# A change to a kernel

A Trainium2 kernel in raw Bass. Each change is traced through the code before it is run; then its result is given, and at the end why.

## The inputs

From the reference program:

~~~python
kernel_name = 'mk_gnn_ffn_d4_gnn_r8_fc1d30'
~~~

The reference program's inputs, by name, type and shape:

~~~text
x: float32 [512, 512]
src: int32 [8704]
dst: int32 [8704]
edge_attr_2: float32 [8704, 2]
edge_weight: float32 [8704]
L0_gnn_Wq: float32 [512, 512]
L0_gnn_bq: float32 [512]
L0_gnn_Wk: float32 [512, 512]
L0_gnn_bk: float32 [512]
L0_gnn_Wv: float32 [512, 512]
L0_gnn_bv: float32 [512]
L0_gnn_Wo: float32 [512, 512]
L0_gnn_bo: float32 [512]
L0_ffn_ln1_g: float32 [512]
L0_ffn_ln1_b: float32 [512]
L0_ffn_Wq: float32 [512, 512]
L0_ffn_bq: float32 [512]
L0_ffn_Wk: float32 [512, 512]
L0_ffn_bk: float32 [512]
L0_ffn_Wv: float32 [512, 512]
L0_ffn_bv: float32 [512]
L0_ffn_Wo: float32 [512, 512]
L0_ffn_bo: float32 [512]
L0_ffn_gate_W: float32 [512, 8]
L0_ffn_gate_b: float32 [8]
L0_ffn_W1: float32 [8, 512, 2048]
L0_ffn_b1: float32 [8, 2048]
L0_ffn_W2: float32 [8, 2048, 512]
L0_ffn_b2: float32 [8, 512]
L1_gnn_Wl: float32 [3, 512, 512]
L1_gnn_bl: float32 [3, 512]
L1_gnn_Wr: float32 [3, 512, 512]
L1_gnn_br: float32 [3, 512]
L1_gnn_We: float32 [3, 2, 512]
L1_gnn_att: float32 [3, 512]
L1_gnn_b_out: float32 [3, 512]
L1_gnn_gamma: float32 [3, 512]
L1_gnn_beta: float32 [3, 512]
L1_ffn_ln_g: float32 [512]
L1_ffn_ln_b: float32 [512]
L1_ffn_attn_w: float32 [512, 512]
L1_ffn_attn_b: float32 [512]
L1_ffn_gate_w: float32 [8, 512]
L1_ffn_fc1_w: float32 [8, 2048, 512]
L1_ffn_fc1_b: float32 [8, 2048]
L1_ffn_fc2_w: float32 [8, 512, 2048]
L1_ffn_fc2_b: float32 [8, 512]
L1_ffn_next_w: float32 [512, 512]
L1_ffn_next_b: float32 [512]
L2_gnn_weight: float32 [512, 512]
L2_gnn_bias: float32 [512]
L2_ffn_gate_w: float32 [512, 16]
L2_ffn_w1: float32 [16, 512, 256]
L2_ffn_b1: float32 [16, 256]
L2_ffn_w2: float32 [16, 256, 512]
L2_ffn_b2: float32 [16, 512]
L2_ffn_sw1: float32 [512, 256]
L2_ffn_sb1: float32 [256]
L2_ffn_sw2: float32 [256, 512]
L2_ffn_sb2: float32 [512]
L3_gnn_gate_W: float32 [512, 4]
L3_gnn_gate_b: float32 [4]
L3_gnn_Wl: float32 [4, 2, 512, 512]
L3_gnn_bl: float32 [4, 2, 512]
L3_gnn_Wr: float32 [4, 2, 512, 512]
L3_ffn_router_w: float32 [8, 512]
L3_ffn_w_gate: float32 [8, 512, 1024]
L3_ffn_w_up: float32 [8, 512, 1024]
L3_ffn_w_down: float32 [8, 1024, 512]
~~~

## The kernel

This version passes the check below. Parts that the changes do not touch are left out, as marked.

~~~python
from contextlib import ExitStack
import concourse.bass as bass
import numpy as np
from concourse import mybir
F32 = mybir.dt.float32
F16 = mybir.dt.float16
BF16 = mybir.dt.bfloat16
I32 = mybir.dt.int32
U32 = mybir.dt.uint32
F32R = mybir.dt.float32r
ALU = mybir.AluOpType
ACT = mybir.ActivationFunctionType
AX = mybir.AxisListType
P = 128
N = 512
D = 512
T = N // P
# ... lines 18 to 24 left out
EXPERTS = 8
NEG = -1e30
EPS = 1e-5
FAR = 2.0 ** 50
DEEP = 8
FAR_AHEAD = 16
ROW = D + 16
QUAD = 4
# ... lines 33 to 38 left out
        self.sem, self.base = sem, 0
    def at(self, n):
        return self.base + n
# ... lines 42 to 44 left out
class Chain:
    def __init__(self, eng, ticker):
        self.eng, self.t, self.n, self.loop = eng, ticker, 0, 0
    def link(self, ins):
        self.n += 1
        ins.then_inc(self.t.sem, 1)
        self.eng.wait_ge(self.t.sem, self.t.at(self.n) + self.loop)
    def close(self, total=None):
        self.t.base += self.n if total is None else total
def later(step, first):
    return not isinstance(step, int) or step >= first
# ... lines 56 to 59 left out
def sb(c, k, name, shape, dt=F32, side=None):
    k.uid += 1
    return c.enter_context(k.nc.sbuf_tensor(f"{name}_{k.uid}", shape, dt, side=side))
def signals(c, k, *names):
    new = len(names) - len(k.unused)
    own = [k.unused.pop() for _ in names[max(new, 0):]]
    for n in names[len(own):]:
        k.uid += 1
        own.append(Ticker(k.c.enter_context(k.nc.semaphore(f"{n}_{k.uid}"))))
    c.callback(k.unused.extend, own)
    return own
def done(*pairs):
    for ticker, n in pairs:
        ticker.base += n
# ... lines 74 to 109 left out
class EdgeSort:
# ... lines 111 to 124 left out
        self.slot_f, self.own = sb(c, k, "slot_f", [P, ET]), sb(c, k, "own", [P, EW * WORD])
        self.word = sb(c, k, "word", [P, EW])
    def vector(self, v):
        k, dst, ge, m, rank = self.k, self.dst, self.ge, self.m, self.rank
        off, n_b, tiles, end, slot_f, own = self.off, self.n_b, self.tiles, self.end, self.slot_f, self.own
        ch = Chain(v, k.dve_step)
# ... lines 131 to 185 left out
    def tensor(self, pe):
        k = self.k
        pe.wait_ge(k.counted.sem, k.counted.at(1))
        pe.matmul(k.ps[:, 7, 0:T], k.before[:], self.tot[:], start=True, stop=True)
        pe.matmul(k.ps[:, 7, T:2 * T], k.ones[:], self.tot[:], start=True, stop=True).then_inc(k.ranked.sem, 1)
# ... lines 191 to 210 left out
def split3(v, ch, parts, value, rest):
    ch.link(v.tensor_copy(parts[0], value))
    ch.link(v.tensor_tensor(rest, value, parts[0], ALU.subtract))
    ch.link(v.tensor_copy(parts[1], rest))
    ch.link(v.tensor_tensor(rest, rest, parts[1], ALU.subtract))
# ... lines 216 to 218 left out
        m = pe.matmul(k.ps[:, b, :], k.zero16[:, 0:P], k.zero16[:], start=True, stop=True)
    return m
class Adjacency:
# ... lines 222 to 232 stand in the diff
            parts = sb(c, k, "parts", [P, ET, 7], BF16)
            rest = sb(c, k, "rest", [P, ET, 2])
            oh_s, oh_d = [[sb(c, k, n, [P, N], BF16) for _ in range(self.AHEAD)] for n in ("oh_s", "oh_d")]
            stats, mv = sb(c, k, "stats", [P, T, 6]), sb(c, k, "mv", [P, T, 2])
            rstd = sb(c, k, "rstd", [P, T])
            with k.nc.Block() as block:
# ... lines 239 to 247 left out
                def _(v):
# ... lines 249 to 254 left out
                    def norm(i):
# ... lines 256 to 264 left out
                        elif n == T:
                            for t in range(T):
                                m = v.bn_aggr(mv[:, t, :], stats[:, t, :])
                            m.then_inc(self.stats.sem, 1)
                        elif n == T + 2:
                            v.wait_ge(self.root.sem, self.root.at(1))
                            ch.link(v.reciprocal(rstd[:], rstd[:]))
                        elif T + 3 <= n < 2 * T + 3:
                            t = n - T - 3
                            v.tensor_scalar(k.N[:, t, :], k.X[:, t, :], mv[:, t, 0:1], rstd[:, t:t + 1],
                                            ALU.subtract, ALU.mult).then_inc(self.normed.sem, 1)
                    for i in range(ET):
                        u = i % self.AHEAD
                        if i >= self.AHEAD:
                            v.wait_ge(k.mm.sem, k.mm.at(i - self.AHEAD + 1))
                        v.tensor_scalar(oh_s[u][:], k.ramp[:], k.drawn_src[:, i:i + 1], None, ALU.is_equal)
                        v.tensor_scalar(oh_d[u][:], k.ramp[:], k.drawn_dst[:, i:i + 1], None,
                                        ALU.is_equal).then_inc(k.ready.sem, 1)
# ... lines 283 to 285 left out
                def _(a):
                    a.wait_ge(self.stats.sem, self.stats.at(1))
                    a.activation(rstd[:], mv[:, :, 1], ACT.Sqrt, bias=k.eps[:, 0:1]).then_inc(self.root.sem, 1)
                    for f in range(T):
                        a.wait_ge(self.turned.sem, self.turned.at(f + 1))
                        a.activation(k.NT[:, f, :], k.ps[:, 1 + f % 3, :], ACT.Copy).then_inc(self.columns.sem, 1)
                @block.tensor
                def _(pe):
                    def turn(f):
                        if f == 0:
                            pe.wait_ge(self.normed.sem, self.normed.at(T))
                        if f == 3:
                            pe.wait_ge(self.columns.sem, self.columns.at(1))
# ... lines 299 to 301 left out
                        m.then_inc(self.turned.sem, 1)
                    clear_banks(pe, k, [0])
                    for i in range(ET):
# ... lines 305 to 312 left out
                        m.then_inc(k.mm.sem, 1)
                        if i >= ET - 16 and i % 4 == 0:
                            turn((i - ET + 16) // 4)
            done((k.mm, ET), (k.ready, ET), (k.slot[4], 16), (k.stored[0], 16 + 16 * len(self.empty)), (self.stats, 1), (self.root, 1),
                 (self.normed, T), (self.turned, T), (self.columns, T))
    def scalar(self, a):
# ... lines 319 to 331 stand in the diff
        v.tensor_copy(sums[:], k.ps[:, 0, 0:8 * T].rearrange("p (t c) -> p t c", t=T)).then_inc(self.summed.sem, 1)
        v.wait_ge(self.summed.sem, self.summed.at(1))
        v.tensor_scalar(k.inv_deg[:], sum_, 1.0, None, ALU.min)
# ... lines 335 to 354 stand in the diff
        for t in range(T):
# ... lines 356 to 362 stand in the diff
    nc = k.nc
    with ExitStack() as c:
        stats = sb(c, k, "stats", [P, T, 6])
        mv = sb(c, k, "mv", [P, T, 2])
        rstd = sb(c, k, "rstd", [P, T])
        with nc.Block() as block:
            if early is not None:
# ... lines 370 to 373 left out
            def _(v):
                ch = Chain(v, k.dve_step)
# ... lines 376 to 381 left out
                v.wait_ge(k.copied.sem, k.copied.at(1))
# ... lines 383 to 398 left out
                for f in (1, 3):
                    v.wait_ge(k.mm.sem, k.mm.at(f + 1))
# ... lines 401 to 403 left out
            def _(a):
                a.wait_ge(k.ready.sem, k.ready.at(1))
                a.activation(rstd[:], mv[:, :, 1], ACT.Sqrt, bias=k.eps[:, 0:1]).then_inc(k.copied.sem, 1)
                for f in (0, 2):
                    a.wait_ge(k.mm.sem, k.mm.at(f + 1))
# ... lines 409 to 419 left out
class Norm:
    def __init__(self, k, c, x, rows, cols, gain=None, gain_loaded=None):
        self.k, self.x, self.rows, self.cols, self.gain, self.gain_loaded = k, x, rows, cols, gain, gain_loaded
        self.stats, self.root, self.normed, self.turned, self.cols_v, self.cols_a = signals(
            c, k, "norm_stats", "norm_root", "normed_rows", "norm_turned", "norm_cols_v", "norm_cols_a")
        self.st, self.mv, self.rstd = sb(c, k, "stats", [P, T, 6]), sb(c, k, "mv", [P, T, 2]), sb(c, k, "rstd", [P, T])
    def vector(self, v):
        k, x, rows, mv, rstd, gain = self.k, self.x, self.rows, self.mv, self.rstd, self.gain
        ch = Chain(v, k.dve_step)
        for t in range(T):
            last = v.bn_stats(self.st[:, t, :], x[:, t, :])
        ch.link(last)
        for t in range(T):
            last = v.bn_aggr(mv[:, t, :], self.st[:, t, :])
        last.then_inc(self.stats.sem, 1)
        v.wait_ge(self.root.sem, self.root.at(1))
        ch.link(v.reciprocal(rstd[:], rstd[:]))
        steps = [lambda t: v.tensor_scalar(rows[:, t, :], x[:, t, :], mv[:, t, 0:1], rstd[:, t:t + 1],
                                           ALU.subtract, ALU.mult)]
        if gain:
            v.wait_ge(self.gain_loaded.sem, self.gain_loaded.at(32))
            steps += [lambda t: v.tensor_tensor(rows[:, t, :], rows[:, t, :], gain[0][:], ALU.mult),
                      lambda t: v.tensor_tensor(rows[:, t, :], rows[:, t, :], gain[1][:], ALU.add)]
        for step in steps[:-1]:
            for t in range(T):
                last = step(t)
            ch.link(last)
        for t in range(T):
            steps[-1](t).then_inc(self.normed.sem, 1)
        for f in (1, 3):
            v.wait_ge(self.turned.sem, self.turned.at(f + 1))
            v.tensor_copy(self.cols[:, f, :], k.ps[:, f, :]).then_inc(self.cols_v.sem, 1)
        ch.close()
    def scalar(self, a):
        k = self.k
        a.wait_ge(self.stats.sem, self.stats.at(1))
        a.activation(self.rstd[:], self.mv[:, :, 1], ACT.Sqrt, bias=k.eps[:, 0:1]).then_inc(self.root.sem, 1)
        for f in (0, 2):
            a.wait_ge(self.turned.sem, self.turned.at(f + 1))
            a.activation(self.cols[:, f, :], k.ps[:, f, :], ACT.Copy).then_inc(self.cols_a.sem, 1)
    def tensor(self, pe):
        k = self.k
        keep_busy(pe, k, 7, 9)
        for t in range(T):
            pe.wait_ge(self.normed.sem, self.normed.at(t + 1))
            for f in range(T):
                m = pe.transpose(k.ps[:, f, t * P:(t + 1) * P], self.rows[:, t, f * P:(f + 1) * P], k.ident[:])
                if t == T - 1:
                    m.then_inc(self.turned.sem, 1)
    def wait_cols(self, eng):
        eng.wait_ge(self.cols_v.sem, self.cols_v.at(2))
        eng.wait_ge(self.cols_a.sem, self.cols_a.at(2))
    def done(self):
        done((self.stats, 1), (self.root, 1), (self.normed, T), (self.turned, T), (self.cols_v, 2), (self.cols_a, 2))
def mm_rows(pe, k, bank, cols, w, start=True, stop=True):
    for t in range(T):
        for f in range(T):
            m = pe.matmul(k.ps[:, bank + t, :], cols[:, f, t * P:(t + 1) * P], w[:, f, :],
                          start=start and f == 0, stop=stop and f == T - 1)
    return m
def mm_cols(pe, k, bank, w, cols, start=True, stop=True):
# ... lines 481 to 485 left out
def attention(k, w, mask, base, out, more=None, counts=None, edges=None):
    nc = k.nc
    PAIRS = HEADS // 2
    STEPS = T * PAIRS
    with ExitStack() as c:
        W = [sb(c, k, f"w{j}", [P, T, D]) for j in range(4)]
# ... lines 492 to 494 left out
        E = sb(c, k, "e", [P, 4, 2, N])
        PT = sb(c, k, "pt", [P, 3, 2, N])
        mn, den = sb(c, k, "mn", [P, 4, 2]), sb(c, k, "den", [P, 4, 2])
        def weights(sp):
            for dst, src in ((bq[:], w["bq"]), (bk[:], w["bk"]), (bv[:], bcast(w["bv"])), (bo[:], bcast(w["bo"]))):
                sp.dma_start(dst, src).then_inc(k.loaded.sem, 16)
            for j, m in enumerate((w["Wq"], w["Wk"], w["Wv"], w["Wo"])):
                sp.dma_start(W[j][:], rows_of(m)).then_inc(k.slot[j].sem, 16)
            if more is not None:
                more(sp)
        if counts is not None:
            counts.run(edges, weights)
        else:
            layernorm(k, k.X, k.N, k.NT, early=weights)
        with nc.Block() as block:
            @block.tensor
# ... lines 511 to 518 stand in the diff
                        m.then_inc(k.mm.sem, 1)
                def values():
                    pe.wait_ge(k.slot[2].sem, k.slot[2].at(16))
                    for t in range(T):
                        pe.wait_ge(k.maxed.sem, k.maxed.at(t + 1))
                        for f in range(T):
                            m = pe.matmul(k.ps[:, 4 + t, :], k.NT[:, f, t * P:(t + 1) * P], W[2][:, f, :],
                                          start=(f == 0), stop=(f == T - 1))
                        m.then_inc(k.mm.sem, 1)
                def scores(n):
                    p, t = n // T, n % T
                    if n < 2:
                        pe.wait_ge(k.copied.sem, k.copied.at(2 * n + 2))
                    else:
                        pe.wait_ge(k.ready.sem, k.ready.at(2 * (n - 1)))
                    if t == 0:
                        pe.wait_ge(k.copied.sem, k.copied.at(p + 1))
# ... lines 536 to 540 left out
                def turn(n):
                    for e in range(2):
                        pe.wait_ge(k.probs.sem, k.probs.at(2 * n + e + 1))
                        if n:
                            pe.wait_ge(k.turned[e].sem, k.turned[e].at(n))
# ... lines 546 to 551 left out
                def weigh(n):
                    p, t = n // T, n % T
                    for e in range(2):
                        pe.wait_ge(k.turned[e].sem, k.turned[e].at(n + 1))
                    if n == 0:
                        pe.wait_ge(k.valued.sem, k.valued.at(T))
                    if t == 0 and p >= 2:
                        pe.wait_ge(k.heads.sem, k.heads.at(p - 1))
                    for m in range(T):
                        for e in range(2):
# ... lines 562 to 565 left out
                            if m == T - 1:
                                i.then_inc(k.av.sem, 1)
                def result(f):
                    pe.wait_ge(k.heads.sem, k.heads.at(f + 1))
# ... lines 570 to 572 left out
                    for t in range(T):
                        m = pe.matmul(k.ps[:, t, :], OT[:, f, t * P:(t + 1) * P], W[3][:, f, :],
                                      start=(f == 0), stop=(f == T - 1))
                        if f == T - 1:
# ... lines 577 to 584 stand in the diff
                scores(1)
                values()
                for n in range(2, STEPS + 3):
                    if n < STEPS:
# ... lines 589 to 597 left out
            def _(v):
# ... lines 599 to 609 left out
                def norm(n):
# ... lines 611 to 620 left out
                def heads_of(p):
                    v.wait_ge(k.av.sem, k.av.at(2 * T * (p + 1)))
                    v.tensor_copy(OT[:, p, :], k.ps[:, 6 + p % 2, :]).then_inc(k.heads.sem, 1)
# ... lines 624 to 626 left out
                for t in range(T):
                    v.wait_ge(k.mm.sem, k.mm.at(t + 1))
                    v.tensor_scalar(QT[:, t, :], k.ps[:, t, :], bq[:, t:t + 1], -HD ** -0.5, ALU.add, ALU.mult
                                    ).then_inc(k.copied.sem, 1)
# ... lines 631 to 648 left out
                for t in range(T):
                    v.wait_ge(k.mm.sem, k.mm.at(3 * T + t + 1))
# ... lines 651 to 653 left out
            def _(a):
# ... lines 655 to 657 left out
                for t in range(T):
                    a.wait_ge(k.mm.sem, k.mm.at(T + t + 1))
                    a.activation(KT[:, t, :], k.ps[:, T + t, :], ACT.Identity, bias=bk[:, t:t + 1]
                                 ).then_inc(k.maxed.sem, 1)
                for n in range(STEPS + 2):
# ... lines 663 to 668 left out
                    if n >= 2:
                        if n >= 5:
                            a.wait_ge(k.av.sem, k.av.at(2 * (n - 4)))
                        for e in range(2):
                            a.wait_ge(k.tp.sem, k.tp.at(2 * (n - 2) + e + 1))
                            a.activation(PT[:, (n - 2) % 3, e, :], k.ps[:, 4 + e, :],
                                         ACT.Copy).then_inc(k.turned[e].sem, 1)
# ... lines 676 to 680 left out
class Routing:
    def __init__(self, k, c, cols, gate, bias, width, how, choices):
        self.k, self.cols, self.gate, self.bias, self.width, self.how = k, cols, gate, bias, width, how
        self.choices = choices
        self.g = sb(c, k, "gate", [P, T, width])
        self.gb = sb(c, k, "gate_b", [P, width])
# ... lines 687 to 690 left out
        self.at = sb(c, k, "at", [P, T, 8], U32)
        self.atf = sb(c, k, "atf", [P, T, 8])
        self.masks = sb(c, k, "masks", [P, T, choices, 8])
        self.wt = sb(c, k, "wt", [P, T, choices])
    def sync(self, sp):
# ... lines 696 to 712 stand in the diff
                                               self.wt)
        ch = Chain(v, k.dve_step)
        if width < 8:
            ch.link(v.memset(lg[:], NEG))
        v.wait_ge(k.gate_turned.sem, k.gate_turned.at(1))
        logits = k.ps[:, bank, 0:T * 8].rearrange("p (t e) -> p t e", t=T)[:, :, 0:width]
        if self.bias is not None:
            ch.link(v.tensor_tensor(lg[:, :, 0:width], logits, self.gb[:].unsqueeze(1).to_broadcast([P, T, width]),
                                    ALU.add))
        else:
            ch.link(v.tensor_copy(lg[:, :, 0:width], logits))
# ... lines 724 to 746 left out
        else:
            v.tensor_tensor(sm[:], top[:, :, 1], top[:, :, 0], ALU.subtract).then_inc(k.gate_ready.sem, 1)
# ... lines 749 to 753 left out
    def scalar(self, a, bank=0):
        k = self.k
        a.wait_ge(k.gate_mm.sem, k.gate_mm.at(1))
        a.activation(self.logits_at[0:self.width, :], k.ps[0:self.width, bank, :], ACT.Copy).then_inc(k.gate_rows.sem, 1)
        a.wait_ge(k.gate_ready.sem, k.gate_ready.at(1))
        if self.how != "top2":
            a.activation(self.lg[:], self.lg[:], ACT.Exp).then_inc(k.gate_exped.sem, 1)
        else:
            a.activation(self.mx[:], self.sm[:], ACT.Exp).then_inc(k.gate_exped.sem, 1)
    def done(self):
        k = self.k
        done((k.gate_loaded, 32 if self.bias is not None else 16), (k.gate_mm, 1), (k.gate_rows, 1), (k.gate_turned, 1), (k.gate_ready, 1), (k.gate_exped, 1))
class RoutedFfn:
    def __init__(self, k, c, r, norm, granules, w, hidden, gated, spread, result, beside=None, spare=None, y=None):
        self.k, self.r, self.norm, self.granules, self.w, self.gated, self.beside = k, r, norm, granules, w, gated, beside
        self.rows, self.out = norm.rows, y
        self.summed, self.last_placed, self.last_turned, self.last_cols, self.last_added = signals(
            c, k, "rows_summed", "last_placed", "last_turned", "last_cols", "last_added")
        self.kept = [Ticker(k.c.enter_context(k.nc.semaphore(f"ffn_kept{granules}_{u}"))) for u in range(2)]
        self.spread, self.result = spread[0:granules * P, :], result[0:granules * P, :]
# ... lines 774 to 781 left out
        self.b1 = None if gated else [sb(c, k, "b1", [P, HT]) for _ in range(2)]
# ... lines 783 to 797 left out
        self.own, self.own_i = sb(c, k, "own", [P, G + 2]), sb(c, k, "own_i", [P, G + 2], I32)
# ... lines 799 to 821 left out
        for at, ticker in ((0, k.ffn_first[u]), (half, k.ffn_second[u])):
# ... lines 823 to 832 left out
    def counts(self):
# ... lines 834 to 959 left out
    def scalar(self, a):
        k, quads, ins = self.k, self.quads, self.ins
        self.norm.scalar(a)
        self.r.scalar(a)
        signal = k.ffn_act if self.gated else k.ffn_hidden
        def step(g):
            u = g % 2
            if g:
                a.wait_ge(k.ffn_out.sem, k.ffn_out.at(g))
            for q in range(quads):
                a.wait_ge(k.ffn_mm.sem, k.ffn_mm.at(quads * g + q + 1))
                if self.gated:
                    if q or g:
                        a.wait_ge(k.ffn_hidden.sem, k.ffn_hidden.at(quads * g + q))
                    a.activation(self.act[:], k.ps[:, 1 + (q * 2) % 4, :], ACT.Silu).then_inc(k.ffn_act.sem, 1)
                    if q == quads - 1:
                        a.wait_ge(k.ffn_out.sem, k.ffn_out.at(g + 1))
                        if g >= 2:
                            a.wait_ge(self.kept[u].sem, self.kept[u].at(16 * (g // 2)))
                        a.activation(self.y[u], k.ps[:, 5 + u, :], ACT.Copy).then_inc(k.ffn_y.sem, 1)
                else:
                    for s in range(T):
                        i = a.activation(self.hT[:, q * T + s, :], k.ps[:, 1 + q % 4, s * P:(s + 1) * P],
                                         ACT.Gelu_apprx_tanh, bias=self.b1[u][:, q * T + s:q * T + s + 1])
                    i.then_inc(k.ffn_hidden.sem, 1)
        def after(g):
            a.wait_ge(signal.sem, signal.at(quads * g))
            if self.gated:
                a.wait_ge(k.ffn_y.sem, k.ffn_y.at(g))
            n = self.granules - g
            if n:
                a.sem_inc(signal.sem, quads * n)
                if self.gated:
                    a.sem_inc(k.ffn_y.sem, n)
        self.walk(a, step, after)
# ... lines 995 to 1002 left out
        ch = Chain(v, k.dve_step)
# ... lines 1004 to 1009 left out
        n_e, before = k.ps[:, 2, 0:EXPERTS], k.ones[:, 0:EXPERTS]
# ... lines 1011 to 1032 left out
        ch = Chain(v, k.dve_step)
# ... lines 1034 to 1102 left out
        ch = Chain(v, k.dve_step)
# ... lines 1104 to 1151 left out
        last = gp.value_load(self.own_i[0:1, G + 1:G + 2], min_val=first, max_val=G - 1)
# ... lines 1153 to 1193 left out
class Gat:
# ... lines 1195 to 1224 left out
        self.W = [spare[:, u * T * D:(u + 1) * T * D].rearrange("p (f n) -> p f n", f=T) for u in range(2)]
# ... lines 1226 to 1232 left out
        self.part, self.wc = sb(c, k, "part", [P, QUAD]), sb(c, k, "wc", [P, 2])
# ... lines 1234 to 1257 left out
    def at(self, words, i, width):
        if i < T:
            return width * i
        x, s = words[i // WORD], 2 * (i % WORD) - {P: 0, D: 2}[width]
        return (x >> s if s > 0 else x << -s if s < 0 else x) & (width * (T - 1))
# ... lines 1263 to 1347 left out
    def tensor(self, pe):
        k = self.k
        for l in range(self.LAYERS):
            if l == 0:
                for t in range(T):
                    self.turn_rows(pe, 0, t)
                pe.wait_ge(self.dst_out.sem, self.dst_out.at(1))
                pe.transpose(k.psb[0:EA, 7, 0:P], self.dstb, k.identb[:]).then_inc(self.dst_turned.sem, 1)
            self.rows(pe, l)
            self.edge_products(pe, l)
            self.adjacency(pe, l, self.maxima(pe, l))
            self.aggregate(pe, l)
# ... lines 1360 to 1399 left out
    def edge_products(self, pe, l):
# ... lines 1401 to 1405 left out
        for quad in range(0, EA, QUAD):
# ... lines 1407 to 1417 left out
            for i in range(quad, quad + QUAD):
                if i < T:
                    pe.wait_ge(self.xr_parts.sem, self.xr_parts.at(T * l + i + 1))
                bank = k.ps[:, (i + T) % DEEP, :]
# ... lines 1422 to 1556 left out
        a.activation(low, total, ACT.Copy, scale=-1.0 / D)
        a.activation(mean, total, ACT.Copy, scale=1.0 / D).then_inc(self.x_stats.sem, 1)
# ... lines 1559 to 1561 left out
        a.activation(var, square, ACT.Copy, scale=1.0 / D).then_inc(self.x_stats.sem, 1)
# ... lines 1563 to 1576 left out
    def vector(self, v):
        k = self.k
        self.ch = ch = Chain(v, k.dve_step)
        for t in range(T):
            ch.link(v.bn_stats(self.st[:, t, :], k.X[:, t, :]))
            v.bn_aggr(self.mv[:, t, :], self.st[:, t, :]).then_inc(self.stats.sem, 1)
            if t:
                self.normalise(v, 0, t - 1, k.X)
        self.normalise(v, 0, T - 1, k.X)
        self.edges.unpack(v, ch)
        v.tensor_copy(self.dstb, k.dst_f[:]).then_inc(self.dst_out.sem, 1)
        v.tensor_scalar(self.dst_far[:], k.dst_f[:], -FAR, None, ALU.mult).then_inc(self.far.sem, 1)
        v.memset(self.XL[:, :, D + 1:ROW], 0.0)
        self.tables(v)
        for l in range(self.LAYERS):
            self.biases(v, l)
            self.edge_logits(v, l, self.source_rows(v, l))
            self.edge_weights(v, l)
            self.gather_up(v, l)
        ch.close()
# ... lines 1597 to 1602 left out
        k, ch = self.k, self.ch
# ... lines 1604 to 1620 left out
        k, ch = self.k, self.ch
# ... lines 1622 to 1632 left out
        k, ch = self.k, self.ch
# ... lines 1634 to 1648 left out
    def source_rows(self, v, l):
        k, ch = self.k, self.ch
# ... lines 1651 to 1659 left out
        for t in range(T):
            bank, parts = k.ps[:, t, :], [self.XP[:, q, t, :] for q in range(2)]
# ... lines 1662 to 1667 left out
    def edge_logits(self, v, l, words):
# ... lines 1669 to 1678 left out
        def linear(i):
            s = (i - QUAD - T) % FAR_AHEAD
            own = self.XL[:, :, D] if i == QUAD else self.G[:, s:s + QUAD, D]
# ... lines 1682 to 1720 left out
        k, ch, h = self.k, self.ch, EA // 2
# ... lines 1722 to 1756 left out
        k, ch = self.k, self.ch
# ... lines 1758 to 1773 left out
        k, ch, rows = self.k, self.ch, self.k.N[:, t, :]
# ... lines 1775 to 1790 left out
        last = v.bn_aggr(self.ahead.mv[:, t, :], self.ahead.st[:, t, :])
# ... lines 1792 to 1831 left out
class Positional:
    FF = 2048
    HT = FF // P
# ... lines 1835 to 1868 left out
def positional_ffn(k, c, x):
# ... lines 1870 to 1875 left out
    with ExitStack() as c:
# ... lines 1877 to 1881 left out
        XA, W = sb(c, k, "xa", [P, T, N]), sb(c, k, "w", [P, T, D])
        N2T = sb(c, k, "n2t", [P, T, D])
        b1, b2 = sb(c, k, "b1", [P, EXPERTS, HT]), sb(c, k, "b2", [P, PAIRS, D])
# ... lines 1885 to 2110 left out
def graph_conv(k, beside):
    nc = k.nc
    AHEAD = 12
    with ExitStack() as c:
# ... lines 2115 to 2118 left out
        W, bias = sb(c, k, "w", [P, T, D]), sb(c, k, "bias", [P, D])
# ... lines 2120 to 2254 left out
class ExpertChoice:
    E, CAP, FF = 16, 32, 256
    HT, GE = FF // P, P // CAP
    GROUPS = E // GE
    AHEAD = 3
    def __init__(self, k, c):
        E, CAP, FF, HT, GROUPS = self.E, self.CAP, self.FF, self.HT, self.GROUPS
# ... lines 2262 to 2265 left out
        self.b1, self.b2 = sb(c, k, "b1", [P, GROUPS, FF]), sb(c, k, "b2", [P, GROUPS, D])
# ... lines 2267 to 2287 left out
def expert_choice_ffn(k, x):
    nc = k.nc
    E, CAP, FF, HT, GE, GROUPS = x.E, x.CAP, x.FF, x.HT, x.GE, x.GROUPS
    with ExitStack() as c:
# ... lines 2292 to 2296 left out
        val, at, at_f = sb(c, k, "val", [E, CAP]), sb(c, k, "at", [E, CAP], U32), sb(c, k, "at_f", [E, CAP])
# ... lines 2298 to 2305 left out
        layernorm(k, k.X, k.N, k.NT, early=lambda sp: x.group(sp, 2))
        with nc.Block() as block:
# ... lines 2308 to 2401 left out
            def _(v):
# ... lines 2403 to 2444 left out
                for t in range(T):
                    v.wait_ge(k.av.sem, k.av.at(5 + t + 1))
# ... lines 2447 to 2449 left out
            def _(a):
                a.wait_ge(k.ready.sem, k.ready.at(1))
                a.activation(lg[:], lg[:], ACT.Exp).then_inc(k.copied.sem, 1)
                for s, n in enumerate((2, 4)):
                    a.wait_ge(k.av.sem, k.av.at(n))
                    a.activation(shT[:, s, :], k.ps[:, 4 + s, :], ACT.Gelu_apprx_tanh, bias=x.sb1[:, s:s + 1]
                                 ).then_inc(k.heads.sem, 1)
                for g in range(GROUPS + 1):
                    if g < GROUPS:
                        a.wait_ge(k.tp.sem, k.tp.at(g + 1))
                        if g >= 2:
                            a.wait_ge(k.mm.sem, k.mm.at(g - 1))
                        a.activation(tokT[g % 2][:].rearrange("p f n -> p (f n)"), k.ps[:, 4, :], ACT.Copy
                                     ).then_inc(k.turned[0].sem, 1)
                        a.wait_ge(k.maxed.sem, k.maxed.at(g + 1))
                        a.activation(h[g % 2][:], h[g % 2][:], ACT.Gelu_apprx_tanh).then_inc(k.exped.sem, 1)
                    if g:
# ... lines 2467 to 2469 left out
                        a.activation(hT[(g - 1) % 2][:].rearrange("p s n -> p (s n)"), k.ps[:, 7, 0:HT * P],
                                     ACT.Copy).then_inc(k.turned[1].sem, 1)
            @block.gpsimd
            def _(gp):
                gp.wait_ge(k.stored[0].sem, k.stored[0].at(16))
                gp.wait_ge(k.copied.sem, k.copied.at(2))
# ... lines 2476 to 2479 left out
        done((k.av, 5 + T), (k.ready, 3), (k.copied, 2), (k.mm, GROUPS), (k.maxed, GROUPS), (k.exped, GROUPS),
             (k.out, GROUPS), (k.probs, GROUPS), (k.tp, GROUPS), (k.hidden_turned, GROUPS), (k.turned[0], GROUPS),
             (k.turned[1], GROUPS), (k.heads, HT), (k.valued, 1), (k.stored[0], 16),
             *[(k.pool_slot[t], 16) for t in range(T)])
def sage(k):
    nc, i_ = k.nc, k.i
    E = 4
    with ExitStack() as c:
        r = Routing(k, c, k.NT, i_["L3_gnn_gate_W"], i_["L3_gnn_gate_b"], E, "gates", 2)
        masks, wt = r.masks, r.wt
# ... lines 2490 to 2496 stand in the diff
        def weights(sp, e, u):
            for q, m in enumerate((i_["L3_gnn_Wl"], i_["L3_gnn_Wr"])):
                for l in range(2):
                    sp.dma_start(W[u][2 * l + q][:], m[bass.ds(e, 1), l].rearrange(
# ... lines 2501 to 2503 left out
            sp.dma_start(b1[u][:], i_["sage_b1"][bass.ds(e, 1), :].to_broadcast([P, D])
                         ).then_inc(k.slot[u].sem, 16)
        def loads(sp):
            r.sync(sp)
# ... lines 2508 to 2514 stand in the diff
                    step(u, u, 0)
                with eng.Fori(1, E // 2) as j:
                    for u in range(2):
                        step(j * 2 + u, u, j)
            @block.sync
            def _(sp):
                loads(sp)
                for e in range(2, E):
                    sp.wait_ge(k.heads.sem, k.heads.at(e - 1))
                    weights(sp, e, e % 2)
# ... lines 2525 to 2573 stand in the diff
                        a.activation(H1[:, t, :], k.ps[:, t, :], ACT.Relu, bias=b0[u][:, t:t + 1]
                                     ).then_inc(k.copied.sem, 1)
                walk(a, step)
# ... lines 2577 to 2583 stand in the diff
                    ch.link(v.scalar_tensor_tensor(wE[:, t, :], masks[:, t, 1, :], wt[:, t, 1:2], wE[:, t, :],
                                                   ALU.mult, ALU.add))
# ... lines 2586 to 2610 stand in the diff
    with ExitStack() as c:
        k = Kernel(nc, i, c)
        (k.loaded, k.mm, k.ready, k.copied, k.maxed, k.exped, k.probs, k.tp, k.av, k.heads, k.out,
         k.dve_step, k.pool_step, k.valued) = [Ticker(c.enter_context(nc.semaphore(n))) for n in (
             "loaded", "mm", "ready", "copied", "maxed", "exped", "probs", "tp", "av", "heads", "out",
             "dve_step", "pool_step", "valued")]
        k.slot = [Ticker(c.enter_context(nc.semaphore(f"slot{j}"))) for j in range(6)]
        k.pool_slot = [Ticker(c.enter_context(nc.semaphore(f"pool_slot{j}"))) for j in range(FAR_AHEAD)]
        k.turned = [Ticker(c.enter_context(nc.semaphore(f"turned{j}"))) for j in range(2)]
# ... lines 2620 to 2626 left out
        k.gain_loaded = Ticker(c.enter_context(nc.semaphore("gain_loaded")))
# ... lines 2628 to 2631 left out
        k.ffn_first, k.ffn_second, k.ffn_third, k.ffn_tok = [
            [Ticker(c.enter_context(nc.semaphore(f"{n}{u}"))) for u in range(2)] for n in (
                "ffn_first", "ffn_second", "ffn_third", "ffn_tok")]
        k.ffn_back = [[Ticker(c.enter_context(nc.semaphore(f"ffn_back{q}{t}"))) for t in range(T)] for q in range(2)]
        k.emptied, k.ffn_sent = [Ticker(c.enter_context(nc.semaphore(n))) for n in ("emptied", "ffn_sent")]
# ... lines 2637 to 2643 stand in the diff
        k.node_i, k.node_f = sb(c, k, "node_i", [P, T], I32), sb(c, k, "node_f", [P, T])
        k.src_i, k.own = sb(c, k, "src_i", [P, EA], I32), sb(c, k, "own", [P, EA], I32)
        k.words = sb(c, k, "words", [P, EW], I32)
# ... lines 2647 to 2649 left out
        k.inv_deg, k.has_out = sb(c, k, "inv_deg", [P, T]), sb(c, k, "has_out", [P, T])
# ... lines 2651 to 2659 left out
        spread, result = [nc.dram_tensor(n, (G3 * P, D), F32).ap() for n in ("spread_d", "result_d")]
        cp = c.enter_context(ExitStack())
        with ExitStack() as ce:
# ... lines 2663 to 2665 left out
            k.drawn_ea = sb(cs, k, "drawn_ea", [P, ET, 2], side="right")
            k.drawn_ew = sb(cs, k, "drawn_ew", [P, ET], side="right")
            k.ramp_i = k.N[:, 0, :].bitcast(I32)
# ... lines 2669 to 2675 stand in the diff
                                             bk=i["g_bk"], bv=i["L0_gnn_bv"], bo=i["L0_gnn_bo"]), k.no_edge, k.X, k.X, counts=counts, edges=edges)
            with ExitStack() as c1:
                O = sb(c1, k, "O", [P, T, D])
# ... lines 2679 to 2685 left out
                with ExitStack() as c2:
                    norm = Norm(k, c2, O, k.N, k.NT, gb, k.gain_loaded)
# ... lines 2688 to 2704 left out
        ffn = RoutedFfn(k, c, r3, Norm(k, c, k.X, k.N, k.NT), G3,
                        dict(Wg=i["L3_ffn_w_gate"], Wu=i["L3_ffn_w_up"], Wd=i["L3_ffn_w_down"]), 1024, True,
                        spread, result, y=y)
        ffn.run()
def kernel(**inputs):
# ... lines 2710 to 2712 left out
    def columns(v, tiles):
        return np.ascontiguousarray(np.swapaxes(v.reshape(*v.shape[:-1], tiles, P), -1, -2))
    def turned(w):
# ... lines 2716 to 2739 left out
~~~

## The check

Each version is built for the chip and then run in the instruction-level simulator with its race detector on. The run must end, and the outputs must be finite and agree with the reference within bounds. A version can fail by a data race, a semaphore race, a deadlock, NaN or inf, wrong values, a read of memory that it has not written, or a refusal by the build. The simulator fills memory that was never written with NaN and refuses most reads of bytes that still belong to an earlier tile.

## Change 1, to the kernel above

~~~diff
--- before.py
+++ after.py
@@ -222,11 +222,9 @@
     AHEAD = 4
     def __init__(self, k, c, empty):
         self.k, self.empty = k, empty
-        (self.summed, self.copied, self.spread, self.diagonal, self.stats, self.root, self.normed, self.turned,
-         self.columns) = signals(c, k, "sums_out", "counts_out", "degrees_spread", "diagonal", "early_stats",
-                                 "early_root", "early_rows", "early_turned", "early_columns")
+        self.summed, self.copied, self.stats, self.root, self.normed, self.turned, self.columns = signals(
+            c, k, "sums_out", "counts_out", "early_stats", "early_root", "early_rows", "early_turned", "early_columns")
         self.sums, self.inv = sb(c, k, "sums", [P, T, 8]), sb(c, k, "inv", [P, T])
-        self.diag = sb(c, k, "diag", [P, T, P])
     def run(self, edges, early):
         k = self.k
         with ExitStack() as c:
@@ -319,13 +317,6 @@
         k = self.k
         for t in range(T):
             a.activation(k.C[:, t, :], k.ps[:, T + t, :], ACT.Copy).then_inc(self.copied.sem, 1)
-    def tensor(self, pe):
-        k = self.k
-        pe.wait_ge(self.copied.sem, self.copied.at(T))
-        pe.wait_ge(self.spread.sem, self.spread.at(1))
-        for t in range(T):
-            m = pe.matmul(k.ps[:, 7, t * P:(t + 1) * P], k.ones[:], self.diag[:, t, :], start=True, stop=True)
-        m.then_inc(self.diagonal.sem, 1)
     def degrees(self, v, ch):
         k, sums, inv = self.k, self.sums, self.inv
         sum_ = sums[:, :, 6]
@@ -335,20 +326,13 @@
         ch.link(v.tensor_scalar(inv[:], sum_, 1.0, None, ALU.max))
         ch.link(v.reciprocal(inv[:], inv[:]))
         ch.link(v.tensor_tensor(k.inv_deg[:], k.inv_deg[:], inv[:], ALU.mult))
-        for t in range(T):
-            last = v.tensor_scalar(self.diag[:, t, :], k.ident[:], k.inv_deg[:, t:t + 1], None, ALU.mult)
-        last.then_inc(self.spread.sem, 1)
     def means(self, v, ch):
         k, sums, inv = self.k, self.sums, self.inv
         mean = k.ea[:, 0:T, :]
         v.wait_ge(self.copied.sem, self.copied.at(T))
-        v.wait_ge(self.diagonal.sem, self.diagonal.at(1))
         for t in range(T):
-            last = v.tensor_tensor(k.Cn[:, t, :], k.C[:, t, :], k.ps[:, 7, :], ALU.mult)
-        last.then_inc(self.summed.sem, 1)
-        for t in range(T):
-            v.tensor_scalar(k.no_edge[:, t, :], k.C[:, t, :], 0.0, -NEG, ALU.is_equal, ALU.mult)
-        ch.link(v.tensor_reduce(k.has_out[:], k.C[:], AX.X, ALU.max))
+            v.tensor_scalar(k.no_edge[:, t, :], k.C[:, t, :].bitcast(F32), 0.0, -NEG, ALU.is_equal, ALU.mult)
+        ch.link(v.tensor_reduce(k.has_out[:], k.C[:].bitcast(F32), AX.X, ALU.max))
         ch.link(v.tensor_scalar(k.has_out[:], k.has_out[:], 0.0, None, ALU.is_gt))
         ch.link(v.tensor_tensor(mean, sums[:, :, 0:2], sums[:, :, 2:4], ALU.add))
         ch.link(v.tensor_tensor(mean, mean, sums[:, :, 4:6], ALU.add))
@@ -356,7 +340,7 @@
             last = v.tensor_scalar(k.ea[:, t, :], k.ea[:, t, :], inv[:, t:t + 1], None, ALU.mult)
         ch.link(last)
     def done(self):
-        done((self.summed, 2), (self.copied, T), (self.spread, 1), (self.diagonal, 1))
+        done((self.summed, 1), (self.copied, T))
 def keep_busy(pe, k, bank, n):
     clear_banks(pe, k, [bank] * n)
 def layernorm(k, x, rows, cols, gain=None, relu=False, early=None, gain_loaded=None):
@@ -511,8 +495,10 @@
             def _(pe):
                 def columns(bank, w):
                     for t in range(T):
-                        if counts is not None and bank + t in (0, 7):
-                            pe.wait_ge(counts.summed.sem, counts.summed.at(1 + (bank + t) // 7))
+                        if counts is not None and bank + t == 0:
+                            pe.wait_ge(counts.summed.sem, counts.summed.at(1))
+                        if counts is not None and bank + t >= T:
+                            pe.wait_ge(counts.copied.sem, counts.copied.at(bank + t - T + 1))
                         for f in range(T):
                             m = pe.matmul(k.ps[:, bank + t, :], w[:, f, t * P:(t + 1) * P], k.NT[:, f, :],
                                           start=(f == 0), stop=(f == T - 1))
@@ -577,8 +563,6 @@
                             m.then_inc(k.mm.sem, 1)
                 pe.wait_ge(k.slot[0].sem, k.slot[0].at(16))
                 columns(0, W[0])
-                if counts is not None:
-                    counts.tensor(pe)
                 pe.wait_ge(k.slot[1].sem, k.slot[1].at(16))
                 columns(4, W[1])
                 scores(0)
@@ -696,17 +680,22 @@
         sp.dma_start(self.g[:], rows_of(self.gate)).then_inc(self.k.gate_loaded.sem, 16)
         if self.bias is not None:
             sp.dma_start(self.gb[:], bcast(self.bias)).then_inc(self.k.gate_loaded.sem, 16)
-    def tensor(self, pe, bank=0):
+    def products(self, pe, bank=0):
         k, width = self.k, self.width
         pe.wait_ge(k.gate_loaded.sem, k.gate_loaded.at(32 if self.bias is not None else 16))
         for f in range(T):
             m = pe.matmul(k.ps[0:width, bank, :], self.g[:, f, :], self.cols[:, f, :], start=(f == 0), stop=(f == T - 1))
         m.then_inc(k.gate_mm.sem, 1)
+    def turns(self, pe, bank=0):
+        k, width = self.k, self.width
         pe.wait_ge(k.gate_rows.sem, k.gate_rows.at(1))
         for t in range(T):
             m = pe.transpose(k.ps[:, bank, t * 8:t * 8 + width], self.logits_at[0:width, t * P:(t + 1) * P],
                              k.ident[0:width, 0:width])
         m.then_inc(k.gate_turned.sem, 1)
+    def tensor(self, pe, bank=0):
+        self.products(pe, bank)
+        self.turns(pe, bank)
     def vector(self, v, bank=0, chosen=None):
         k, width, how, choices = self.k, self.width, self.how, self.choices
         lg, mx, sm, top, at, atf, masks, wt = (self.lg, self.mx, self.sm, self.top, self.at, self.atf, self.masks,
@@ -2490,7 +2479,8 @@
         r.logits_at = sb(c, k, "logits_at", [P, N])
         wE = sb(c, k, "wE", [P, T, 8])
         A0 = sb(c, k, "A0", [P, T, N])
-        H1, PR, o = [sb(c, k, n, [P, T, D]) for n in ("H1", "PR", "o")]
+        H1, o = [sb(c, k, n, [P, T, D]) for n in ("H1", "o")]
+        hi, lo = [sb(c, k, n, [P, T, D], F32R) for n in ("hi", "lo")]
         W = [[sb(c, k, "w", [P, T, D]) for _ in range(4)] for _ in range(2)]
         b0 = [sb(c, k, "b0", [P, T]) for _ in range(2)]
         b1 = [sb(c, k, "b1", [P, D]) for _ in range(2)]
@@ -2508,7 +2498,9 @@
             for u in range(2):
                 weights(sp, u, u)
         norm = Norm(k, c, k.X, k.N, k.NT)
-        neighbors, meant, emptied = signals(c, k, "neighbors", "meant", "sage_emptied")
+        diag, inv_row = sb(c, k, "diag", [P, T, P]), sb(c, k, "inv_row", [P, N])
+        neighbors, meant, emptied, parted, spread, rowed, inverse = signals(
+            c, k, "neighbors", "meant", "sage_emptied", "rows_parted", "degrees_spread", "degrees_rowed", "inverse_row")
         with nc.Block() as block:
             def walk(eng, step):
                 for u in range(2):
@@ -2525,49 +2517,74 @@
             @block.tensor
             def _(pe):
                 norm.tensor(pe)
-                for t in range(T):
+                norm.wait_cols(pe)
+                r.products(pe, 7)
+                pe.wait_ge(spread.sem, spread.at(1))
+                for t in range(T):
+                    m = pe.matmul(k.ps[:, T, t * P:(t + 1) * P], k.ones[:], diag[:, t, :], start=True, stop=True)
+                m.then_inc(rowed.sem, 1)
+                def own(u, t, start):
                     for f in range(T):
-                        m = pe.matmul(k.ps[:, T + t, :], k.N[:, f, t * P:(t + 1) * P], k.Cn[:, f, :], start=(f == 0),
-                                      stop=(f == T - 1))
-                    m.then_inc(neighbors.sem, 1)
-                norm.wait_cols(pe)
-                r.tensor(pe, 3)
+                        pe.matmul(k.ps[:, t, :], W[u][1][:, f, t * P:(t + 1) * P], k.NT[:, f, :],
+                                  start=(start and f == 0), stop=False)
+                def means():
+                    for t in range(T):
+                        if t == 0:
+                            pe.wait_ge(parted.sem, parted.at(T))
+                            pe.wait_ge(inverse.sem, inverse.at(1))
+                        if t == T - 1:
+                            pe.wait_ge(meant.sem, meant.at(1))
+                        for part in (hi, lo):
+                            for s in range(T):
+                                m = pe.matmul(k.ps[:, T + t % 3, :], part[:, s, t * P:(t + 1) * P], k.C[:, s, :],
+                                              start=(part is hi and s == 0), stop=(part is lo and s == T - 1))
+                        m.then_inc(neighbors.sem, 1)
                 def step(e, u, j):
                     pe.wait_ge(k.slot[u].sem, k.slot[u].at(96) + j * 96)
                     if not later(e, 1):
-                        pe.wait_ge(meant.sem, meant.at(T))
+                        own(u, 0, True)
+                        r.turns(pe, 7)
+                        for t in range(1, T):
+                            own(u, t, True)
+                        means()
                     for t in range(T):
                         if later(e, 1):
                             pe.wait_ge(emptied.sem, emptied.at(t + 1) + (e - 1) * T)
+                            own(u, t, True)
+                        for f in range(T):
+                            if not later(e, 1) and t == 0:
+                                pe.wait_ge(meant.sem, meant.at(f + 1))
+                            m = pe.matmul(k.ps[:, t, :], W[u][0][:, f, t * P:(t + 1) * P], A0[:, f, :],
+                                          start=False, stop=(f == T - 1))
+                        m.then_inc(k.mm.sem, 1)
+                    for t in range(T):
                         if not later(e, 1) and t == T - 1:
                             pe.wait_ge(k.gate_ready.sem, k.gate_ready.at(1))
-                        for w, x in ((W[u][0], A0), (W[u][1], k.NT)):
-                            for f in range(T):
-                                m = pe.matmul(k.ps[:, t, :], w[:, f, t * P:(t + 1) * P], x[:, f, :],
-                                              start=(f == 0 and x is A0), stop=(f == T - 1 and x is not A0))
-                        m.then_inc(k.mm.sem, 1)
-                    for t in range(T):
                         for f in range(T):
                             if t == 0:
                                 pe.wait_ge(k.copied.sem, k.copied.at(f + 1) + e * T)
                             m = pe.matmul(k.ps[:, T + t, :], H1[:, f, t * P:(t + 1) * P], W[u][2][:, f, :],
                                           start=(f == 0), stop=(f == T - 1))
                         m.then_inc(k.tp.sem, 1)
-                    mm_rows(pe, k, 0, H1, W[u][3], stop=False)
+                    for t in range(T):
+                        for f in range(T):
+                            m = pe.matmul(k.ps[:, t, :], H1[:, f, t * P:(t + 1) * P], W[u][3][:, f, :],
+                                          start=(f == 0), stop=(f == T - 1))
+                        m.then_inc(k.av.sem, 1)
                     pe.wait_ge(k.ready.sem, k.ready.at(1) + e)
                     for t in range(T):
-                        for s in range(T):
-                            m = pe.matmul(k.ps[:, t, :], k.Cn[:, s, t * P:(t + 1) * P], PR[:, s, :],
-                                          start=False, stop=(s == T - 1))
+                        for part in (hi, lo):
+                            for s in range(T):
+                                m = pe.matmul(k.ps[:, T + t, :], k.C[:, s, t * P:(t + 1) * P], part[:, s, :],
+                                              start=(part is hi and s == 0), stop=(part is lo and s == T - 1))
                         m.then_inc(k.out.sem, 1)
                 walk(pe, step)
             @block.scalar
             def _(a):
                 norm.scalar(a)
-                for t in range(T):
-                    a.wait_ge(neighbors.sem, neighbors.at(t + 1))
-                    a.activation(A0[:, t, :], k.ps[:, T + t, :], ACT.Copy).then_inc(meant.sem, 1)
-                r.scalar(a, 3)
+                a.wait_ge(rowed.sem, rowed.at(1))
+                a.activation(inv_row[:], k.ps[:, T, :], ACT.Copy).then_inc(inverse.sem, 1)
+                r.scalar(a, 7)
                 def step(e, u, j):
                     for t in range(T):
                         a.wait_ge(k.mm.sem, k.mm.at(t + 1) + e * T)
@@ -2577,7 +2594,23 @@
             @block.vector
             def _(v):
                 norm.vector(v)
-                r.vector(v, 3)
+                ch = Chain(v, k.dve_step)
+                for t in range(T):
+                    last = v.tensor_scalar(diag[:, t, :], k.ident[:], k.inv_deg[:, t:t + 1], None, ALU.mult)
+                last.then_inc(spread.sem, 1)
+                for t in range(T):
+                    last = v.tensor_copy(hi[:, t, :], k.N[:, t, :])
+                ch.link(last)
+                for t in range(T):
+                    v.tensor_tensor(lo[:, t, :], k.N[:, t, :], hi[:, t, :].bitcast(F32), ALU.subtract
+                                    ).then_inc(parted.sem, 1)
+                v.wait_ge(inverse.sem, inverse.at(1))
+                for t in range(T):
+                    v.wait_ge(neighbors.sem, neighbors.at(t + 1))
+                    v.tensor_tensor(A0[:, t, :], k.ps[:, T + t % 3, :], inv_row[:], ALU.mult
+                                    ).then_inc(meant.sem, 1)
+                ch.close()
+                r.vector(v, 7)
                 ch = Chain(v, k.dve_step)
                 for t in range(T):
                     ch.link(v.tensor_scalar(wE[:, t, :], masks[:, t, 0, :], wt[:, t, 0:1], None, ALU.mult))
@@ -2586,25 +2619,30 @@
                 ch.close()
                 ch = Chain(v, k.dve_step)
                 def step(e, u, j):
-                    ch.n, ch.loop = T * u, j * (2 * T)
+                    ch.n, ch.loop = 3 * T * u, j * (6 * T)
                     for t in range(T):
                         v.wait_ge(k.tp.sem, k.tp.at(t + 1) + e * T)
-                        m = v.tensor_copy(PR[:, t, :], k.ps[:, T + t, :])
+                        ch.link(v.tensor_copy(hi[:, t, :], k.ps[:, T + t, :]))
+                        m = v.tensor_tensor(lo[:, t, :], k.ps[:, T + t, :], hi[:, t, :].bitcast(F32), ALU.subtract)
                     m.then_inc(k.ready.sem, 1)
                     for t in range(T):
+                        v.wait_ge(k.av.sem, k.av.at(t + 1) + e * T)
+                        v.tensor_tensor(o[:, t, :], k.ps[:, t, :], b1[u][:], ALU.add).then_inc(emptied.sem, 1)
+                    v.wait_ge(emptied.sem, emptied.at(T) + e * T)
+                    for t in range(T):
                         v.wait_ge(k.out.sem, k.out.at(t + 1) + e * T)
-                        v.tensor_tensor(o[:, t, :], k.ps[:, t, :], b1[u][:], ALU.add).then_inc(emptied.sem, 1)
-                        v.wait_ge(emptied.sem, emptied.at(t + 1) + e * T)
+                        ch.link(v.scalar_tensor_tensor(o[:, t, :], k.ps[:, T + t, :], k.inv_deg[:, t:t + 1],
+                                                       o[:, t, :], ALU.mult, ALU.add))
                         ch.link(v.tensor_scalar(o[:, t, :], o[:, t, :], 0.0, wE[:, t, bass.ds(e, 1)],
                                                 ALU.max, ALU.mult))
                         m = v.tensor_tensor(k.X[:, t, :], k.X[:, t, :], o[:, t, :], ALU.add)
                     m.then_inc(k.heads.sem, 1)
                     v.wait_ge(k.heads.sem, k.heads.at(1) + e)
                 walk(v, step)
-                ch.close(T * E)
+                ch.close(3 * T * E)
         norm.done()
         r.done()
-        done((neighbors, T), (meant, T), (emptied, T * E))
+        done((neighbors, T), (meant, T), (emptied, T * E), (parted, T), (k.av, T * E), (spread, 1), (rowed, 1), (inverse, 1))
         done((k.heads, E), (k.slot[0], 48 * E), (k.slot[1], 48 * E), (k.mm, T * E), (k.copied, T * E), (k.ready, E),
              (k.tp, T * E), (k.out, T * E))
 def program(nc, i, y):
@@ -2637,7 +2675,8 @@
         k.stored = [Ticker(c.enter_context(nc.semaphore(f"stored{j}"))) for j in range(2)]
         k.ps = c.enter_context(nc.psum_tensor("ps", [P, 8, 512], F32))
         k.psb = k.ps[:].bitcast(BF16)
-        k.X, k.N, k.NT, k.Cn = [sb(c, k, n, [P, T, D]) for n in ("X", "N", "NT", "Cn")]
+        k.X, k.N, k.NT = [sb(c, k, n, [P, T, D]) for n in ("X", "N", "NT")]
+        k.C = sb(c, k, "C", [P, T, N], F32R)
         k.ident, k.ones, k.before = [sb(c, k, n, [P, P]) for n in ("ident", "ones", "before")]
         k.identb, k.onesb, k.beforeb = [sb(c, k, n, [P, P], BF16) for n in ("identb", "onesb", "beforeb")]
         k.zrow, k.ramp_f, k.ramp = sb(c, k, "zrow", [P, N]), sb(c, k, "ramp_f", [P, N]), sb(c, k, "ramp", [P, N], F16)
@@ -2669,7 +2708,7 @@
             edges = EdgeSort(k, ce, cs)
             r0 = Routing(k, ce, k.NT, i["L0_ffn_gate_W"], i["L0_ffn_gate_b"], EXPERTS, "top1", 1)
             with ExitStack() as c0:
-                k.C, k.no_edge = [sb(c0, k, n, [P, T, D]) for n in ("C", "no_edge")]
+                k.no_edge = sb(c0, k, "no_edge", [P, T, N])
                 constants(k, edges)
                 counts = Adjacency(k, c0, [result[g * P:(g + 1) * P, :] for g in range(EXPERTS - 1, G3)])
                 attention(k, dict(Wq=i["L0_gnn_Wq"], Wk=i["L0_gnn_Wk"], Wv=i["L0_gnn_Wv"], Wo=i["L0_gnn_Wo"], bq=i["g_bq"],
~~~

### Trace

1. The hunks, in order.
- Adjacency: drops signals `spread` and `diagonal` and buffer `diag`.
- Adjacency: `tensor` (bank 7) is removed. `degrees` loses its diagonal. `means` loses `k.Cn` and reads `k.C` bitcast to F32. `done` becomes `summed` 1, `copied` T.
- attention: `columns` waits `summed` for bank 0 and `copied` for banks 4 to 7. The call `counts.tensor(pe)` goes.
- Routing: `tensor` is split into `products` and `turns`.
- sage buffers: `PR` becomes `hi`, `lo` (F32R). `diag` and `inv_row` are new, with signals `parted`, `spread`, `rowed`, `inverse`.
- sage PE: inverse row in bank 4, gate in bank 7, means in banks 4, 5, 6, 4. Own and neighbour terms go to banks 0-3, W2 products to 4-7, W3 products to 0-3 (`av`), aggregation to 4-7 (`out`).
- sage ACT: copies `inv_row`, then routes on bank 7.
- sage DVE: builds the splits and `A0`, then does three links per tile in each expert step.
- program: persistent `k.C` in F32R replaces `k.Cn`; `no_edge` stays in c0.

2. Attention banks. ACT signals `copied` once per `k.ps[:, T + t, :]` read, t = 0..3. `columns(4, W[1])` waits `copied.at(bank + t - T + 1)`: bank 4 waits 1, bank 7 waits 4. Bank 0 waits `summed.at(1)`, posted by the copy of `k.ps[:, 0, ...]`. `summed` now rises once and `copied` four times, which matches `done`. With the old bank 7 product gone, nothing else of Adjacency needs that bank after ACT's read of it. This handover is ordered.

3. `means`: DVE waits `copied.at(T)`, so `k.C` is complete. The `no_edge` writes precede the linked `tensor_reduce`. F32R and F32 are both four bytes, so the bitcasts keep shape. Whether left-out lines still name `k.Cn` cannot be seen, and no verdict rests on it.

4. Space in sage. `PR` at 8 KiB becomes 16 KiB, and `diag` and `inv_row` add 2 KiB each: 12 KiB of growth. Visible large buffers are X, N, NT, C at 32 KiB, five tiles at 40, weights at 64, biases 4, logits 2 and the new two 4. That is about 146 KiB before small constants, against roughly 208 KiB, so no shortage is shown.

5. sage opening: can it deadlock? PE runs norm, `wait_cols`, `products` in bank 7, waits `spread` (DVE posts it right after norm), then posts `rowed`. ACT waits `rowed`, posts `inverse`, then waits `gate_mm`, already posted, and posts `gate_rows`. PE `turns` passes, then `means` waits `parted.at(4)` and `inverse.at(1)`. DVE posts both prerequisites before waiting `neighbors`. It enters `r.vector(v, 7)` only after four A0 tiles, and `gate_turned` is posted by then. No cycle appears.

6. Opening banks. ACT reads bank 4 before `inverse`, and PE overwrites it after that wait. Means t = 3 reuses bank 4 (T + 3 % 3) after `meant.at(1)`, posted by DVE's read of it. PE's W2 products for expert 0 write bank 4 only after `meant.at(4)`, and bank 7 only after `gate_ready.at(1)`, posted after the logits were taken. Own terms start banks 0-3 once; the later `start=False` products add onto those bits.

7. Values. `ones.T @ diag` gives inv_deg per column, and A0 is (N.T C) times that row, the same scaling as the old `k.Cn`. The second aggregation scales node partitions with `k.inv_deg[:, t:t + 1]`. `hi` plus the remainder `lo` covers the value. The `start` flags hit only part hi, s = 0. Both matmul operands are F32R.

8. Chain counts: four links on `hi`, then per tile `scalar_tensor_tensor` and `tensor_scalar`, so 4 + 8 = 12 = 3T. Base `3 * T * u`, loop `6 * T`, close `3 * T * E` all agree.

9. Within one expert, banks 4-7. DVE reads bank T + t into `hi` and `lo`, then posts `ready`. PE waits `ready.at(1) + e` before overwriting those banks with the aggregation. DVE then waits `out.at(t + 1) + e * T` and reads `k.ps[:, T + t, :]` again. That second read is followed only by chain increments, and by `k.heads` after the last tile.

10. Does anything hold PE's next write of banks 4-7 until that second read is over? Take expert 0 then 1. DVE posts `emptied` 1..4 while adding `k.ps[:, t, :]` and `b1`, before it waits `out`. PE, having issued the expert 0 aggregation, enters step 1 and waits `slot[1]` at 96 (preloaded by `weights(sp, 1, 1)`), then `emptied.at(t + 1) + 0`, values 1..4, all posted before the second read. It posts `mm` 5..8. ACT waits only `mm` and posts `copied` 5..8. PE waits `copied.at(f + 1) + T` and issues the W2 products into `k.ps[:, T + t, :]`, start on bank 4. None of these waits depends on DVE's `scalar_tensor_tensor`.

11. Could a weight load close it? For expert 2, SP waits `heads.at(1)`, meaning expert 0 is finished; the reads at risk belong to expert 1. For expert 3 it waits heads 2, and expert 2's reads are at risk. The load lags one expert too far each time. The next `ready` wait on PE comes after the W2 writes. In the old code aggregation ended in banks 0-3, and `emptied` was posted by the instruction reading it; here `emptied` guards 0-3 only.

12. So PE's W2 writes of expert e + 1 to banks 4-7 and DVE's reads of expert e's aggregation are unordered. The Trainium skill's PSUM page says two engines must be kept apart by semaphore per bank and quadrant, or a collision follows with wrong data. The PE work between them only makes an overlap less likely; it orders nothing.

13. `hi` and `lo` for e + 1 are written after `tp` of e + 1, which PE posts in order after its reads of expert e. H1 is rewritten after `mm` of e + 1, likewise. Those are ordered.

14. Weighing: the opening, counts, flags and scaling hold, and no deadlock shows. The missing order in steps 10 to 12 exists on every schedule, first between experts 0 and 1. The forecast is that the race detector reports a PSUM access pair on banks 4-7 before any numeric comparison.

Verdict before the run: it fails with a data race (chance of passing: 5 in 100).

### Result

The version failed with a data race.

~~~text
PsumBankConflict: PSUM bank conflict (core 0): PE WRITE(ps) and the earlier DVE READ(ps) both use PSUM bank 4, partitions 0-31, and nothing orders them: the earlier instruction is DVE instruction #2425 and engine PE is only synchronized with DVE instructions through #2424.
Prior Instruction I-24921 : DVE TensorScalarPtr wait:S[out]>=69 out=[dt.float32@o_348_set:[[2048, 128], [1, 512]]] in=[dt.float32@ps_set+2048:[[4096, 128], [1, 512]], dt.float32@inv_deg_24_set:[[4, 128], [1, 1]], dt.float32@o_348_set:[[2048, 128], [1, 512]]] op0=AluOpType.mult reverse0=False op1=AluOpType.add reverse1=False apply_transpose=False is_tensor_scalar_addr=False is_scalar_tensor_tensor=True is_tensor_tensor_scan=False negate_second_output=False  update:S[dve_step]++1
Current Instruction I-24463 :  PE Matmult wait:S[copied]>=17 out=[dt.float32@ps_set+2048:[[4096, 128], [1, 512]]] in=[dt.float32@w_357_set:[[2048, 128], [1, 512]], dt.float32@H1_347_set:[[2048, 128], [1, 128]]] start_tensor_calc=True stop_tensor_calc=False tile_size=(128, 128) tile_position=(0, 0) 
~~~

## Trying a fix

Steps 10 to 12 found this fault. DVE #2425, waiting for `out` at 69, is the `scalar_tensor_tensor` read of bank 4. The unordered write is PE's first W2 product, waiting for `copied` at 17. PE's knowledge of DVE ends at #2424, which fits the last `emptied` add.

~~~diff
--- before.py
+++ after.py
@@ -2561,4 +2561,6 @@
                         if not later(e, 1) and t == T - 1:
                             pe.wait_ge(k.gate_ready.sem, k.gate_ready.at(1))
+                        if later(e, 1) and t == 0:
+                            pe.wait_ge(k.heads.sem, k.heads.at(0) + e)
                         for f in range(T):
                             if t == 0:
~~~

`heads` rises once per expert, after all four linked bank reads, so a count of e before expert e's W2 products covers expert e - 1 on banks 4 to 7. The previous `out` posts need nothing behind this wait, so no cycle arises; the next `heads` increment needs `tp` from behind it. No total changes. What remains is a fault the early stop hid, such as a numeric error in the F32R split or in a left-out line. Chance of passing: 87 in 100.

The patched version passed the check.

The pass confirms the missing order between DVE's last reads of banks 4-7 and the next W2 products; the patched version was not run on a chip. The wait on `heads` cures the fault. It holds back all four W2 banks until the previous expert's last add into `k.X`, so W2 work no longer overlaps that tail. A signal per tile would free each bank sooner. The own and neighbour products may still run ahead.

## Why change 1 failed

The deciding rule, from the message and the Trainium skill's page on PSUM, is that two engines on one bank and quadrant must be ordered by semaphore. The chip does not stall them: an overlap raises an error and can return wrong data, and a PE write that lands before the read replaces the sums. How often that happens on a chip: not run. Before the change, DVE's only read of banks 4-7 in an expert step came before `ready`, which PE awaited.

The trace in hindsight. Steps 9 to 12 decided it and named the exact pair. Step 10's counts hold. Its placing of the first conflict between experts 0 and 1 is supported by `w_357`: counting buffer names from `H1_347`, that is `W[1][2]`, so the writer is an odd expert, likely expert 1.

Step 5 is false where, after naming `parted.at(4)` and `inverse.at(1)`, it says "DVE posts both prerequisites before waiting `neighbors`". DVE posts `parted`; ACT posts `inverse` after `rowed`, and DVE waits for it too. The absence of a cycle stands, since DVE posts `spread` first.

Step 3 left open whether left-out lines still name `k.Cn`, and step 7 judged the values by reading. The patched version passed the whole check, its comparison with the reference included, so neither hid a fault there.

To carry over. When a change makes an engine read a PSUM bank a second time, or moves a product into another bank, check that a wait before the next write from another engine, direct or through other engines, covers the last read of that bank, not only a read of another bank.
